# A change to a kernel

A Trainium2 kernel in raw Bass. Each change is traced through the code before it is run; then its result is given, and at the end why.

## The inputs

From the reference program:

~~~python
kernel_name = 'mk_adaln_ffn_d4_seqx_r4_1634b2'
~~~

The reference program's inputs, by name, type and shape:

~~~text
x: float32 [2, 1024, 256]
cond_8: float32 [2, 8]
L0_cond_W_up: float32 [8, 512, 256]
L0_cond_b_up: float32 [8, 512]
L0_cond_W_gate: float32 [8, 512, 256]
L0_cond_b_gate: float32 [8, 512]
L0_cond_W_down: float32 [8, 256, 512]
L0_cond_b_down: float32 [8, 256]
L0_ffn_w_q: float32 [2048, 256]
L0_ffn_keys: float32 [8, 64, 2, 128]
L0_ffn_expert_down: float32 [4096, 256]
L0_ffn_expert_up: float32 [4096, 256]
L0_ffn_norm_w: float32 [256]
L1_cond_W_base: float32 [256, 256]
L1_cond_b_base: float32 [256]
L1_cond_As: float32 [8, 16, 256]
L1_cond_Bs: float32 [8, 256, 16]
L1_ffn_base_W: float32 [256, 256]
L1_ffn_base_b: float32 [256]
L1_ffn_shared_A: float32 [16, 256]
L1_ffn_shared_B: float32 [256, 16]
L1_ffn_routed_A: float32 [6, 16, 256]
L1_ffn_routed_B: float32 [6, 256, 16]
L1_ffn_router_W: float32 [6, 256]
L1_ffn_router_b: float32 [6]
L2_cond_skill_gate: float32 [8, 256, 1024]
L2_cond_skill_up: float32 [8, 256, 1024]
L2_cond_skill_down: float32 [8, 1024, 256]
L2_cond_shared_gate: float32 [256, 1024]
L2_cond_shared_up: float32 [256, 1024]
L2_cond_shared_down: float32 [1024, 256]
L2_ffn_w_gate: float32 [768, 256]
L2_ffn_w_up: float32 [768, 256]
L2_ffn_w_down: float32 [256, 768]
L3_cond_weight: float32 [8, 256, 256]
L3_cond_mask: float32 [256, 256]
L3_cond_bias: float32 [256]
L3_ffn_in_proj_w: float32 [768, 256]
L3_ffn_in_proj_b: float32 [768]
L3_ffn_out_proj_w: float32 [256, 256]
L3_ffn_out_proj_b: float32 [256]
L3_ffn_ln1_g: float32 [256]
L3_ffn_ln1_b: float32 [256]
L3_ffn_ln2_g: float32 [256]
L3_ffn_ln2_b: float32 [256]
L3_ffn_wg: float32 [256, 8]
L3_ffn_w1: float32 [8, 256, 1024]
L3_ffn_b1: float32 [8, 1024]
L3_ffn_w2: float32 [8, 1024, 256]
L3_ffn_b2: float32 [8, 256]
~~~

## The kernel

This version passes the check below. Parts that the changes do not touch are left out, as marked.

~~~python
from contextlib import ExitStack
import concourse.bass as bass
from concourse import mybir
F32 = mybir.dt.float32
U32 = mybir.dt.uint32
ALU = mybir.AluOpType
ACT = mybir.ActivationFunctionType
AX_X = mybir.AxisListType.X
P = 128
B, S, D = 2, 1024, 256
T = B * S
C = D // P
BLK = 512
NBLK = T // BLK
BPB = S // BLK
# ... lines 16 to 18 left out
HEADS, DK, TOPK, NKEYS = 8, 128, 8, 64
NEXP = NKEYS * NKEYS
NG = 2 * HEADS
SLOTS = HEADS * TOPK
TPB = BLK // P
# ... lines 24 to 26 left out
R1 = 16
E1 = 6
R1ALL = (E1 + 1) * R1
# ... lines 30 to 34 left out
QB = 32
ROUND = 12582912.0
HD = 64
E3 = 8
FF = 1024
CAP = T // E3
class Steps:
    def __init__(self, sem, base=0):
        self.sem, self.base, self.n = sem, base, 0
    def did(self, instruction):
        instruction.then_inc(self.sem, 1)
        self.n += 1
    def settle(self, engine):
        engine.wait_ge(self.sem, self.base + self.n)
class Stage:
    def __init__(self, nc, name):
        self.nc, self.name, self.ctx = nc, name, ExitStack()
# ... lines 52 to 56 left out
    def sb(self, name, shape, dt=F32):
        return self.ctx.enter_context(self.nc.sbuf_tensor(f"{self.name}_{name}", shape, dt))
    def ps(self, name, shape):
        return self.ctx.enter_context(self.nc.psum_tensor(f"{self.name}_{name}", shape, F32))
    def sem(self, name):
        return self.ctx.enter_context(self.nc.semaphore(f"{self.name}_{name}"))
    def block(self):
        return self.ctx.enter_context(self.nc.Block())
def begin(nc, a, g):
    with Stage(nc, "begin") as st:
        sb, ps, sem = st.sb, st.ps, st.sem
# ... lines 68 to 98 left out
        cond_load, nload, ahead = sem("cond_load"), sem("nload"), sem("ahead")
        xload = [sem(f"xload{q}") for q in range(NBLK)]
# ... lines 101 to 110 left out
        blocks = [slice(q * BLK, (q + 1) * BLK) for q in range(NBLK)]
        per_round = BLK // NKEYS
        @block.sync
        def _(sp):
            def load_x(q):
                sp.dma_start(x[:, :, blocks[q]], a["x"][:, :, blocks[q]]).then_inc(xload[q], 16)
            def load_w(b):
                e = sp.value_load(g.best[0:1, b * 8:b * 8 + 1], min_val=0, max_val=E8 - 1)
                of = a["cond0"][bass.ds(e, 1), :, :].rearrange("a p n -> p (a n)")
# ... lines 120 to 222 left out
        def _(pe):
# ... lines 224 to 239 left out
            def fold(r, part):
                if part == 0:
                    pe.wait_ge(copied, r)
                c = r // 2
                for k in range(part * per_round // 2, (part + 1) * per_round // 2):
                    n = (r % 2) * per_round + k
                    mm = pe.matmul(ps_f[:, k * NKEYS:(k + 1) * NKEYS], g.wq[:, n, c * P:(c + 1) * P], g.keys[:, n, :],
                                   start=(k == 0), stop=True, skip_group_check=True)
                if part == 1:
                    mm.then_inc(folded, 1)
# ... lines 250 to 281 left out
        def _(act):
# ... lines 283 to 286 left out
            def deviation(q):
                act.wait_ge(ms_ready, q + 1)
                act.activation(ms[:], ps_v[:], ACT.Sqrt, bias=g.eps[:, 0:1]).then_inc(ms_done, 1)
            act.wait_ge(consts, 4)
            for q in range(NBLK):
                b = q // BPB
                act.wait_ge(out_load[b], 16)
                for m in range(M0):
# ... lines 295 to 298 left out
                    act.activation(su[:, m, :], ps_u[m % 2][:], ACT.Silu, bias=b_up[b][:, m:m + 1]).then_inc(su_done, 1)
# ... lines 300 to 303 left out
                for c in range(C):
                    act.wait_ge(down_ready, q * C + c + 1)
                    act.activation(xc[:, c, :], ps_d[:, c, :], ACT.Identity, bias=b_down[b][:, c:c + 1]).then_inc(xc_done, 1)
# ... lines 307 to 312 stand in the diff
PAIRS = 16
WJ = NJ
WC = 64
# ... lines 316 to 320 left out
def peer(nc, a, g):
    with Stage(nc, "peer") as st:
        sb, ps, sem = st.sb, st.ps, st.sem
# ... lines 324 to 343 left out
        codes = sb("codes", [P, 3, SLOTS])
        ps_h = [ps(f"ps_h{i}", [P, 2, PB]) for i in range(2)]
        ps_w = ps("ps_w", [P, 2, PAIRS, WJ])
# ... lines 347 to 353 stand in the diff
        a_done, beq_done, b_done = sem("a_done"), sem("beq_done"), sem("b_done")
        w_begun, w_ready, p_done, o_ready, x_done = sem("w_begun"), sem("w_ready"), sem("p_done"), sem("o_ready"), sem("x_done")
        block = st.block()
        per_tile = NG + 1 + 2 * HEADS + 3 + 1 + 2 * 3 + 1 + 2 + 1 + 2
        @block.sync
        def _(sp):
# ... lines 360 to 368 stand in the diff
                n = i * PT + t
                if t == 0:
                    pe.wait_ge(xt_done, i + 1)
# ... lines 372 to 376 left out
                mm.then_inc(sim_ready, 1)
            def turn(i, t):
# ... lines 379 to 383 left out
                pe.transpose(ps_t[0:SLOTS, P:2 * P], flat[:, P:P + SLOTS], g.ident[:]).then_inc(turned, 1)
            def act_rows(i, group):
# ... lines 386 to 392 left out
                mm.then_inc(h_ready, 1)
            def weigh(i, c):
# ... lines 395 to 399 left out
                for m in range(PAIRS):
                    for k in range(P // WC):
                        of = slice(WC * k, WC * k + WC)
# ... lines 403 to 456 left out
        def _(act):
# ... lines 458 to 472 left out
            def ahead(i, half, route=True):
# ... lines 474 to 517 left out
        def _(dve):
            def pick(i, t):
# ... lines 520 to 599 left out
            def work(i, half, first=False, last=False, route=True):
                for c in range(CHUNKS):
# ... lines 602 to 620 left out
                    dve.tensor_tensor(acts, ps_w[:].rearrange("p z m j -> p z j m"), acts, ALU.mult).then_inc(p_done, 1)
# ... lines 622 to 637 left out
            work(NPB - 1, 1, last=True, route=False)
            add_out(NPB - 2)
            add_out(NPB - 1)
            dve.wait_ge(x_done, NPB)
# ... lines 642 to 660 stand in the diff
        gate = sb("gate", [P, T // P, 8])
        g8 = sb("g8", [P, T // P, 8])
        gi = sb("gi", [P, T // P, 8], U32)
        gif = sb("gif", [P, T // P, 8])
        hot = sb("hot", [P, 2, T // P, E1])
# ... lines 666 to 786 stand in the diff
                pe.wait_ge(hw_done, q + 1)
# ... lines 788 to 810 stand in the diff
        def _(dve):
            s = Steps(vstep)
            def then(*ops):
# ... lines 814 to 839 stand in the diff
            then(dve.tensor_reduce(total[:], ex[:], AX_X, ALU.add))
            then(dve.reciprocal(inv[:], total[:]))
            then(dve.tensor_tensor(gate[:, :, 0:E1], ex[:], inv[:].unsqueeze(2).to_broadcast(all_e), ALU.mult))
            then(*[dve.max(g8[:, t, :], gate[:, t, :]) for t in range(tiles)])
            then(*[dve.max_index(gi[:, t, :], g8[:, t, :], gate[:, t, :]) for t in range(tiles)])
            then(dve.tensor_copy(gif[:], gi[:]))
            then(*[dve.tensor_tensor(hot[:, z, :, :], g.iota_a[:, 0:E1].unsqueeze(1).to_broadcast(all_e),
                                     gif[:, :, z:z + 1].to_broadcast(all_e), ALU.is_equal) for z in range(2)])
            then(dve.tensor_tensor(sparse[:], hot[:, 0, :, :], hot[:, 1, :, :], ALU.add))
            then(dve.tensor_tensor(sparse[:], sparse[:], gate[:, :, 0:E1], ALU.mult))
            then(dve.tensor_reduce(total[:], sparse[:], AX_X, ALU.add))
# ... lines 851 to 864 stand in the diff
                    weighted(q + 1)
# ... lines 866 to 880 stand in the diff
    def __init__(self, st, w):
        self.w, self.peak, self.scale, self.inv = w, st.sb("peak", [P, NQB]), st.sb("scale", [P, NQB]), st.sb("inv", [P, NQB])
        self.scaled, self.step = st.sem("four_scaled"), st.sem("four_step")
    def peaks(self, dve, i):
        part = slice(i * NQB // 4, (i + 1) * NQB // 4)
        dve.tensor_reduce(self.peak[:, part], self.w[:, part, :], AX_X, ALU.max, apply_absolute_value=True).then_inc(self.scaled, 1)
    def scales(self, dve):
        dve.wait_ge(self.scaled, 4)
        dve.tensor_scalar(self.scale[:], self.peak[:], 1.0 / 7, 1e-12, ALU.mult, ALU.max).then_inc(self.scaled, 1)
        dve.wait_ge(self.scaled, 5)
        dve.reciprocal(self.inv[:], self.scale[:]).then_inc(self.scaled, 1)
        dve.wait_ge(self.scaled, 6)
    def rounded(self, pool):
        wide = [P, NQB, QB]
        w = self.w[:]
        pool.tensor_tensor(w, w, self.inv[:].unsqueeze(2).to_broadcast(wide), ALU.mult).then_inc(self.step, 1)
        pool.wait_ge(self.step, 1)
        pool.tensor_scalar(w, w, ROUND, ROUND, ALU.add, ALU.subtract).then_inc(self.step, 1)
# ... lines 899 to 901 left out
        pool.tensor_tensor(w, w, self.scale[:].unsqueeze(2).to_broadcast(wide), ALU.mult).then_inc(self.step, 1)
        pool.wait_ge(self.step, 4)
def skills(nc, a, g):
    with Stage(nc, "skills") as st:
        sb, ps, sem = st.sb, st.ps, st.sem
# ... lines 907 to 914 left out
        ps_u = [ps(f"ps_u{i}", [P, BLK]) for i in range(2)]
        acc = [[ps(f"acc{k}{c}", [P, BLK]) for c in range(C)] for k in range(BPB)]
        ws = sb("ws", [P, E3, C * D])
# ... lines 918 to 923 stand in the diff
        d_ready, y_done = sem("d_ready"), sem("y_done")
# ... lines 925 to 930 stand in the diff
            for name, buf in (("l3_w", ws), ("l3_mask", mask), ("l3_win", g.w_in), ("l3_bin", g.b_in), ("l3_bbot", g.b_bot)):
                sp.dma_start(buf[:], a[name]).then_inc(ahead, 16)
            for b in range(B):
                for s in range(2):
                    if (b, s) == (0, 0):
                        continue
                    e = sp.value_load(g.pair_idx[0:1, b * 8 + s:b * 8 + s + 1], min_val=0, max_val=E8 - 1)
# ... lines 938 to 943 stand in the diff
            s = Steps(mixed)
            wide = [P, C * D]
            pool.wait_ge(ahead, 16 * 5)
            for b in range(B):
                for e in range(E3):
# ... lines 949 to 951 left out
                    else:
                        s.did(pool.tensor_tensor(term[:], ws[:, e, :], y, ALU.mult))
                        s.settle(pool)
                        s.did(pool.tensor_tensor(g.wb[:, b, :], g.wb[:, b, :], term[:], ALU.add))
# ... lines 956 to 961 stand in the diff
            s.settle(pool)
        @block.tensor
        def _(pe):
            pe.sem_inc(d_ready, 1)
            def down(b, j):
# ... lines 967 to 969 left out
                if j == 0:
                    pe.wait_ge(y_done, b * (BPB * C) + 1)
# ... lines 972 to 991 left out
        def _(act):
# ... lines 993 to 1004 left out
            act.wait_ge(y_done, NBLK * C + 1)
        @block.vector
        def _(dve):
# ... lines 1008 to 1020 left out
            dve.wait_ge(y_done, BPB * C + 1)
            for c in range(C):
                dve.tensor_reduce(g.y_peaks[:, c:c + 1], g.y[:, c, 0:S], AX_X, ALU.max, apply_absolute_value=True).then_inc(peaked, 1)
            for k in range(BPB):
                for c in range(C):
                    n = k * C + c
                    dve.wait_ge(y_done, BPB * C + n + 2)
                    dve.tensor_reduce(g.y_peaks[:, C + n:C + n + 1], g.y[:, c, S + k * BLK:S + (k + 1) * BLK], AX_X, ALU.max,
                                      apply_absolute_value=True).then_inc(peaked, 1)
            dve.wait_ge(peaked, C + BPB * C)
NSLOT = 5
STEPS = [(q, h) for q in range(NBLK) for h in range(MQ // 2)]
def quant_ffn(nc, a, g):
    with Stage(nc, "quant") as st:
        sb, ps, sem = st.sb, st.ps, st.sem
        wt = [g.qw[:, z * NQW:(z + 1) * NQW].rearrange("p (c i) -> p c i", c=C) for z in range(2)]
        wd = g.qw[:, 2 * NQW:3 * NQW].rearrange("p (m d) -> p m d", m=MQ)
        turned = g.qw[:].rearrange("p (r n) -> p r n", n=4 * P)
# ... lines 1039 to 1046 stand in the diff
        top = sb("top", [P, 5])
        alltop = sb("alltop", [P, 5])
        scale = sb("scale", [P, 5])
        unit = sb("unit", [P, 6])
        inv = sb("inv", [P, 5])
        ps_m = [ps(f"ps_m{i}", [P, BLK]) for i in range(5)]
        ps_w = [ps(f"ps_w{i}", [P, C, D]) for i in range(3)]
        n_ring = len(ps_m)
        vstep, spread, mm_ready, kept = sem("vstep"), sem("spread"), sem("mm_ready"), sem("kept")
        rounded, whole, sig_done, x_done, d_ready = sem("rounded"), sem("whole"), sem("sig_done"), sem("x_done"), sem("d_ready")
        loads = [sem(f"loads{i}") for i in range(NSLOT)]
        folded, w_kept = sem("folded"), sem("w_kept")
        block = st.block()
        marks = {}
# ... lines 1061 to 1068 left out
        order = (0, 1, 3, 2, 4)
        n_down = n_up + NBLK * MQ
        def part(t, i):
            q, h = STEPS[i]
# ... lines 1073 to 1078 stand in the diff
                    sp.wait_ge(folded, n - NSLOT + 1)
                for buf, name in ((w1, "l3_w1"), (w2, "l3_w2")):
                    sp.dma_start(buf[n % NSLOT][:], a[name][e][:, 2 * i:2 * i + 2, :]).then_inc(loads[n % NSLOT], 16)
        @block.vector
        def _(dve):
            s = Steps(vstep)
            def then(op):
                s.did(op)
                s.settle(dve)
# ... lines 1088 to 1110 left out
            for q in range(NBLK + 1):
# ... lines 1112 to 1115 left out
                if q > 0:
                    y = g.y[:, :, (q - 1) * BLK:q * BLK]
                    dve.wait_ge(vstep, marks["x", q - 1])
# ... lines 1119 to 1133 left out
            for i in range(len(STEPS)):
                if i + 1 < len(STEPS):
                    ints(i + 1)
                dve.wait_ge(sig_done, i + 1)
                then(dve.tensor_scalar(sig[i % 2][:], sig[i % 2][:], 65535.0 / 65536, 192.0, ALU.min, ALU.add))
                then(dve.scalar_tensor_tensor(out=part(gate, i), in0=sig[i % 2][:], scalar=192.0, in1=part(gate, i),
# ... lines 1140 to 1145 stand in the diff
            gather(3, peaks[:, 1, :])
            dve.wait_ge(kept, n_up + 2 * len(STEPS))
            peak(part(up, len(STEPS) - 1), peaks[:, 2, len(STEPS) - 1:len(STEPS)])
# ... lines 1149 to 1168 left out
            for q in range(NBLK):
                for c in range(C):
                    n = q * C + c
                    dve.wait_ge(d_ready, n + 1)
                    xs = g.x[:, c, q * BLK:(q + 1) * BLK]
                    dve.scalar_tensor_tensor(out=xs, in0=ps_m[n % n_ring][:], scalar=scale[:, 4:5], in1=xs,
                                             op0=ALU.mult, op1=ALU.add).then_inc(x_done, 1)
# ... lines 1176 to 1181 stand in the diff
            pool.wait_ge(spread, 5)
        @block.tensor
        def _(pe):
# ... lines 1185 to 1197 left out
            def fold(n):
                e, i = divmod(n, 4)
                pe.wait_ge(loads[n % NSLOT], 32 * (n // NSLOT + 1))
                if i == 0 and e >= 3:
                    pe.wait_ge(w_kept, e - 2)
                for f in range(2):
                    for c in range(C):
                        mm = pe.matmul(ps_w[e % 3][:, c, :], w1[n % NSLOT][:, f, c * P:(c + 1) * P], w2[n % NSLOT][:, f, :],
                                       start=(i == 0 and f == 0 and c == 0), stop=(i == 3 and f == 1), skip_group_check=True)
                mm.then_inc(folded, 1)
            for n, r in enumerate(first_rounds):
                turn(n, r)
            pe.wait_ge(kept, n_gate)
            for q in range(NBLK):
# ... lines 1212 to 1217 stand in the diff
            for i in range(len(STEPS)):
                for k in range(2 * i, 2 * i + 2):
# ... lines 1220 to 1225 stand in the diff
            for q in range(NBLK):
                pe.wait_ge(vstep, marks["o", 3 * q + 2])
                for c in range(C):
                    n = q * C + c
                    if n >= n_ring:
                        pe.wait_ge(x_done, n - n_ring + 1)
# ... lines 1232 to 1236 left out
        def _(act):
            def keep(n, to):
                act.wait_ge(mm_ready, n + 1)
                act.activation(to, ps_m[n % n_ring][:], ACT.Copy).then_inc(kept, 1)
# ... lines 1241 to 1243 left out
            def round_gate(i, n):
                act.wait_ge(vstep, marks["inv", n])
                if n == 3:
                    act.wait_ge(vstep, marks["gated", i])
                act.activation(part(gate, i), part(gate, i), ACT.Identity, bias=magic[:, 0:1],
                               scale=inv[:, n:n + 1]).then_inc(rounded, 1)
            def sigmoid(i):
                act.wait_ge(vstep, marks["ints", i])
                if i >= 2:
                    act.wait_ge(vstep, marks["gated", i - 2])
                act.activation(sig[i % 2][:], part(gate, i), ACT.Sigmoid, scale=scale[:, 1:2]).then_inc(sig_done, 1)
            def round_up(i):
                act.wait_ge(vstep, marks["inv", 2])
                act.activation(part(up, i), part(up, i), ACT.Identity, bias=magic[:, 0:1], scale=inv[:, 2:3]).then_inc(whole, 1)
# ... lines 1258 to 1290 left out
def attend(nc, a, g):
    with Stage(nc, "attend") as st:
        sb, ps, sem = st.sb, st.ps, st.sem
# ... lines 1294 to 1305 left out
        presets, m_ready, m_done, dy_done = sem("presets"), sem("m_ready"), sem("m_done"), sem("dy_done")
# ... lines 1307 to 1313 left out
        ahead = sem("ahead")
# ... lines 1315 to 1329 left out
        def _(pe):
# ... lines 1331 to 1339 left out
            def part(r, kind, source):
# ... lines 1341 to 1386 left out
        def _(act):
            def keep_in(n):
                b, k, m = first[n]
                act.wait_ge(m_ready, n + 1)
                act.activation(g.y[:, m, (b * BPB + k) * BLK:(b * BPB + k + 1) * BLK], ps_m[n % 4][:], ACT.Identity,
                               bias=g.b_bot[:, m:m + 1]).then_inc(m_done, 1)
            def keep(r, kind):
                for m in range(C):
# ... lines 1395 to 1398 left out
                    else:
                        act.activation(v1[:, m, r * BLK:(r + 1) * BLK], ps_m[n % 4][:], ACT.Identity,
                                       bias=b_in[:, 2 * C + m:2 * C + m + 1]).then_inc(m_done, 1)
# ... lines 1402 to 1450 left out
NT = T // P
NPAIR = NT // 2
def tail(nc, a, g, out):
    with Stage(nc, "tail") as st:
        sb, ps, sem = st.sb, st.ps, st.sem
# ... lines 1456 to 1464 left out
        logit = sb("logit", [P, NT, E3])
# ... lines 1466 to 1469 left out
        before = sb("before", [P, NT + 1, E3])
# ... lines 1471 to 1482 left out
        ps_l = [x[:, 0:2 * E3].rearrange("p (t e) -> p t e", e=E3) for x in free[0:2]]
        ps_c = [x[:, 0:4 * E3].rearrange("p (k t e) -> p k t e", k=2, e=E3) for x in free[2:4]]
        ps_z = [x[:, 0:D] for x in free[0:2]]
        ps_o = free[2][:].rearrange("p (c n) -> p c n", c=C)
        ps_h = free[3]
        bank = [ps_n[0], ps_n[1], ps_t[0], ps_t[1]]
        presets, vstep, astep, y_done, x_done = sem("presets"), sem("vstep"), sem("astep"), sem("y_done"), sem("x_done")
        spread, spread_done, n_ready, sd_done, t_ready = (
            sem("spread"), sem("spread_done"), sem("n_ready"), sem("sd_done"), sem("t_ready"))
        y1f_done, y1t_step, l_ready, counted, ex_done = (
            sem("y1f_done"), sem("y1t_step"), sem("l_ready"), sem("counted"), sem("ex_done"))
# ... lines 1494 to 1499 left out
        marks = {}
# ... lines 1501 to 1519 left out
        def _(dve):
            s = Steps(vstep)
            def then(*ops):
                for op in ops:
                    s.did(op)
                s.settle(dve)
# ... lines 1526 to 1558 left out
            def count(p):
# ... lines 1560 to 1562 left out
                of = slice(2 * p, 2 * p + 2)
# ... lines 1564 to 1567 left out
            def weigh():
                wide = [P, NT, E3]
# ... lines 1570 to 1638 left out
        def _(pe):
            def products(p):
# ... lines 1641 to 1643 left out
                for i in range(2):
                    at, to = tokens(2 * p + i), ps_n[p % 2]
# ... lines 1646 to 1658 left out
            def logits(p):
                pe.wait_ge(y1f_done, (p + 1) * C)
                if p >= 2:
                    pe.wait_ge(l_done, p - 1)
                for t in range(2 * p, 2 * p + 2):
                    for c in range(C):
                        mm = pe.matmul(ps_l[p % 2][:, t % 2, :], y1f[:, c, tokens(t)], g.wg[:, c, :], start=(c == 0), stop=(c == C - 1))
                mm.then_inc(l_ready, 1)
# ... lines 1667 to 1730 left out
        def _(act):
# ... lines 1732 to 1739 left out
            def deviation(p):
                act.wait_ge(vstep, marks["stats", 0, p])
                act.activation(sd[:, 0, 2 * p:2 * p + 2].unsqueeze(2), mv[:, 0, 2 * p:2 * p + 2, 1:2], ACT.Sqrt,
                               bias=g.eps[:, 1:2]).then_inc(sd_done, 1)
            def keep_rows(p):
                act.wait_ge(t_ready, p + 1)
                for c in range(C):
                    act.activation(y1f[:, c, tokens(2 * p, pair)], ps_t[p % 2][:, c, :], ACT.Identity,
                                   bias=g.cols[:, 2 * C + c:2 * C + c + 1], scale=g.cols[:, C + c:C + c + 1]).then_inc(y1f_done, 1)
# ... lines 1749 to 1766 left out
            act.wait_ge(vstep, marks["shifted"])
            act.activation(ex[:], ex[:], ACT.Exp).then_inc(ex_done, 1)
# ... lines 1769 to 1771 left out
            for t in range(NT):
                if t % 4 == 2 and t + 2 < NT:
                    keep_weights(t // 4 + 1)
                act.wait_ge(vstep, marks["stats", 1, t])
                act.activation(sd[:, 1, t:t + 1], mv[:, 1, t, 1:2], ACT.Sqrt, bias=g.eps[:, 1:2]).then_inc(sd2_done, 1)
# ... lines 1777 to 1785 left out
def program(nc, a, out):
    g = Held()
    with ExitStack() as ctx:
# ... lines 1789 to 1791 left out
        g.pair_idx = ctx.enter_context(nc.sbuf_tensor("all_pair_idx", [1, B * 8], U32))
        g.pair_w = ctx.enter_context(nc.sbuf_tensor("all_pair_w", [P, 2 * B], F32))
        g.ident = ctx.enter_context(nc.sbuf_tensor("all_ident", [P, P], F32))
# ... lines 1795 to 1802 stand in the diff
                g.wq = routing.enter_context(nc.sbuf_tensor("layer0_wq", [P, NG, D], F32))
                g.keys = routing.enter_context(nc.sbuf_tensor("layer0_keys", [P, NG, NKEYS], F32))
                begin(nc, a, g)
            peer(nc, a, g)
        g.y = ctx.enter_context(nc.sbuf_tensor("layers_y", [P, C, T], F32))
        g.b_bot = ctx.enter_context(nc.sbuf_tensor("layer3_b_bot", [P, C], F32))
        g.wb = ctx.enter_context(nc.sbuf_tensor("layer3_wb", [P, B, C * D], F32))
        g.w_in = ctx.enter_context(nc.sbuf_tensor("layer3_w_in", [P, C, 3 * D], F32))
        g.b_in = ctx.enter_context(nc.sbuf_tensor("layer3_b_in", [P, NQKV], F32))
        g.held = ctx.enter_context(nc.sbuf_tensor("layer3_w12", [P, 3 * NQW], F32))
# ... lines 1813 to 1818 stand in the diff
            with Stage(nc, "four") as four:
                g.four = FourBits(four, g.q4)
                g.skill = four.sb("skill", [P, SKILL])
# ... lines 1822 to 1827 left out
        g.cols = ctx.enter_context(nc.sbuf_tensor("layer3_cols", [P, 3 * C], F32))
# ... lines 1829 to 1892 left out
~~~

## The check

Each version is built for the chip and then run in the instruction-level simulator with its race detector on. The run must end, and the outputs must be finite and agree with the reference within bounds. A version can fail by a data race, a semaphore race, a deadlock, NaN or inf, wrong values, a read of memory that it has not written, or a refusal by the build. The simulator fills memory that was never written with NaN and refuses most reads of bytes that still belong to an earlier tile. The race detector takes semaphore waits and drains, with what follows from them, as order. Queue order serves between TensorE's matmuls and transposes, except in the row-tile case below; on another engine it does not order a compute instruction's write after an earlier compute instruction's read, whatever the distance. It also counts as data races, when nothing orders them, two engines on one PSUM bank and 32-partition quadrant, reads included; two matmuls from different row tiles of one tiling mode into one bank and quadrant; and two Pool instructions in which different Q7 cores both read or both write the same 16 partitions, the cores being counted from each operand's start partition. A wait on an engine's compute instruction covers its earlier compute instructions. Most reads of SBUF or PSUM bytes last written under another tensor's name are refused, padding included.

## Change 1, to the kernel above

~~~diff
--- before.py
+++ after.py
@@ -307,6 +307,16 @@
                     act.wait_ge(xc_done, q * C + c + 1)
                     act.activation(sq[:, c, :], xc[:, c, :], ACT.Square).then_inc(sq_done, 1)
             deviation(NBLK - 1)
+LOW = E1 + R1ALL
+CAT = D + LOW
+def early_views(g):
+    e = g.early
+    return {
+        "a_rows": e[:, 0:D], "b_rows": e[:, D:2 * D],
+        "w_base": e[:, 2 * D:4 * D].rearrange("p (c d) -> p c d", c=C),
+        "cat": e[:, 4 * D:4 * D + C * CAT].rearrange("p (c n) -> p c n", c=C),
+        "rb": e[0:LOW, 1772:1772 + D], "cols": e[:, 2028:2028 + 2 * C], "w_rep": e[:, 2032:2032 + B], "rbias": e[:, 2034:2034 + E1],
+    }
 PB = 256
 NPB = T // PB
 PT = PB // P
@@ -347,7 +357,7 @@
         ps_o = ps("ps_o", [P, C, PB])
         ps_s = ps("ps_s", [P, 2, BLK])
         ps_t = ps("ps_t", [P, BLK])
-        xload = sem("xload")
+        xload, early = sem("xload"), sem("early")
         xt_done, sim_ready, sim_read, vstep, seen = sem("xt_done"), sem("sim_ready"), sem("sim_read"), sem("vstep"), sem("seen")
         codes_done, turned, kept = sem("codes_done"), sem("turned"), sem("kept")
         h_ready, gelu_done = sem("h_ready"), sem("gelu_done")
@@ -360,9 +370,20 @@
             def load_x(i):
                 sp.dma_start(xin[:], a["x"][:, :, bass.ds(i * PB, PB)]).then_inc(xload, 16)
             load_x(0)
-            with sp.Fori(1, NPB) as r:
+            with sp.Fori(1, NPB - 1) as r:
                 sp.wait_ge(x_done, r)
                 load_x(r)
+            sp.wait_ge(sim_ready, NPB * PT)
+            v = early_views(g)
+            for name, buf in (("l1_a", v["a_rows"]), ("l1_b", v["b_rows"]), ("l1_w", v["w_rep"]), ("l1_wbase", v["w_base"]),
+                              ("l1_cols", v["cols"]), ("l1_basew", v["cat"][:, :, 0:D]), ("l1_rw", v["cat"][:, :, D:D + E1]),
+                              ("l1_ra", v["cat"][:, :, D + E1:CAT])):
+                sp.dma_start(buf, a[name]).then_inc(early, 16)
+            sp.dma_start(g.early[E1:LOW, 1772:1772 + D], a["l1_rb"]).then_inc(early, 16)
+            sp.dma_start(v["rbias"], a["l1_rbias"].partition_broadcast(P)).then_inc(early, 16)
+            sp.wait_ge(x_done, NPB - 1)
+            load_x(NPB - 1)
+            sp.wait_ge(early, 16 * 10)
         @block.tensor
         def _(pe):
             def scores(i, t):
@@ -642,19 +663,13 @@
 def lora(nc, a, g):
     with Stage(nc, "lora") as st:
         sb, ps, sem = st.sb, st.ps, st.sem
-        a_rows = sb("a_rows", [P, D])
-        b_rows = sb("b_rows", [P, D])
-        w_rep = sb("w_rep", [P, B])
+        v = early_views(g)
+        a_rows, b_rows, w_base, cat = v["a_rows"], v["b_rows"], v["w_base"], v["cat"]
+        rb, cols, w_rep, rbias = v["rb"], v["cols"], v["w_rep"], v["rbias"]
         b_scaled = [sb(f"b_scaled{b}", [P, D]) for b in range(B)]
-        w_base = sb("w_base", [P, C, D])
-        w_eff = [sb(f"w_eff{b}", [P, C, D]) for b in range(B)]
-        cols = sb("cols", [P, 2 * C])
-        base_w = sb("base_w", [P, C, D])
-        ra = sb("ra", [P, C, R1ALL])
-        rb = sb("rb", [R1ALL, D])
-        rw = sb("rw", [P, C, E1])
-        rbias = sb("rbias", [P, E1])
-        xl = sb("xl", [P, C, T])
+        lifted = [sb(f"lifted{b}", [P, C, D]) for b in range(B)]
+        joined = [sb(f"joined{b}", [P, C, CAT]) for b in range(B)]
+        off = sb("off", [P, C + 1])
         logit = sb("logit", [P, T // P, E1])
         peak = sb("peak", [P, T // P])
         ex = sb("ex", [P, T // P, E1])
@@ -666,121 +681,105 @@
         sparse = sb("sparse", [P, T // P, E1])
         total = sb("total", [P, T // P])
         inv = sb("inv", [P, T // P])
-        wide = sb("wide", [P, T // P, R1ALL])
-        hs = sb("hs", [R1ALL, T])
-        hw = [sb(f"hw{i}", [R1ALL, BLK]) for i in range(2)]
+        wide = sb("wide", [P, T // P, LOW])
+        hs = sb("hs", [LOW, T])
+        hw = [sb(f"hw{i}", [LOW, BLK]) for i in range(2)]
         ps_a = ps("ps_a", [P, C, BLK])
         ps_l = ps("ps_l", [P, T // P, 8])
         ps_h = ps("ps_h", [P, BLK])
         ps_o = [ps(f"ps_o{i}", [P, C, BLK]) for i in range(2)]
-        b1 = sb("b1", [P, FF // P * E3])
-        b2 = sb("b2", [E3, D])
-        w2 = [sb(f"w2_{i}", [P, FF // P, D]) for i in range(3)]
-        pick = sb("pick", [P, E3, E3])
-        part = sb("part", [P, E3, D])
-        n_f = FF // P
-        bias_loads, picks, b_step, summed = sem("bias_loads"), sem("picks"), sem("b_step"), sem("summed")
-        w2_loads = [sem(f"w2_loads{i}") for i in range(3)]
-        loads, presets, ahead, q_load = sem("loads"), sem("presets"), sem("ahead"), sem("q_load")
-        scaled, fold_ready, w_done = sem("scaled"), sem("fold_ready"), sem("w_done")
-        xl_ready, xl_done, l_ready, ex_done = sem("xl_ready"), sem("xl_done"), sem("l_ready"), sem("ex_done")
-        h_ready, hs_done, vstep = sem("h_ready"), sem("hs_done"), sem("vstep")
+        presets, ahead, q_load = sem("presets"), sem("ahead"), sem("q_load")
+        scaled, lift_ready, lift_done = sem("scaled"), sem("lift_ready"), sem("lift_done")
+        off_ready, off_done, join_ready, join_done = sem("off_ready"), sem("off_done"), sem("join_ready"), sem("join_done")
+        l_ready, ex_done, h_ready, hs_done, vstep = sem("l_ready"), sem("ex_done"), sem("h_ready"), sem("hs_done"), sem("vstep")
         wide_done, w_ready, hw_done, o_ready, x_done = sem("wide_done"), sem("w_ready"), sem("hw_done"), sem("o_ready"), sem("x_done")
         block = st.block()
-        names = ["l1_a", "l1_b", "l1_w", "l1_wbase", "l1_cols", "l1_basew", "l1_ra", "l1_rb", "l1_rw"]
-        bufs = [a_rows, b_rows, w_rep, w_base, cols, base_w, ra, rb, rw]
-        n_loads = 16 * (len(names) + 1)
         tiles = T // P
         all_e = [P, tiles, E1]
         blocks = [slice(q * BLK, (q + 1) * BLK) for q in range(NBLK)]
+        low_bank = [ps_h[:], ps_a[:, 0, :], ps_a[:, 1, :], ps_h[:]]
+        out_bank = [ps_o[0], ps_o[1], ps_a, ps_o[0]]
         @block.sync
         def _(sp):
-            for name, buf in zip(names, bufs):
-                sp.dma_start(buf[:], a[name]).then_inc(loads, 16)
-            sp.dma_start(rbias[:], a["l1_rbias"].partition_broadcast(P)).then_inc(loads, 16)
-            sp.dma_start(b1[:], a["l3_b1"]).then_inc(bias_loads, 16)
-            sp.dma_start(b2[:], a["l3_b2"]).then_inc(bias_loads, 16)
-            for e in range(3):
-                sp.dma_start(w2[e][:], a["l3_w2"][e]).then_inc(w2_loads[e], 16)
+            sp.dma_start(g.q4[:].rearrange("p n q -> p (n q)"), a["q_w"]).then_inc(q_load, 16)
             e = sp.value_load(g.pair_idx[0:1, 0:1], min_val=0, max_val=E8 - 1)
             sp.dma_start(g.skill[:], a["skills"][bass.ds(e, 1), :, :].rearrange("a p n -> p (a n)")).then_inc(ahead, 16)
-            sp.dma_start(g.q4[:].rearrange("p n q -> p (n q)"), a["q_w"]).then_inc(q_load, 16)
-            for e in range(3, E3):
-                sp.wait_ge(b_step, (e - 2) * n_f)
-                sp.dma_start(w2[e % 3][:], a["l3_w2"][e]).then_inc(w2_loads[e % 3], 16)
             sp.wait_ge(ahead, 16)
         @block.gpsimd
         def _(pool):
+            pool.memset(rb[0:E1, :], 0.0).then_inc(presets, 1)
             pool.memset(gate[:], -1.0).then_inc(presets, 1)
             pool.memset(wide[:], 1.0).then_inc(presets, 1)
-            pool.wait_ge(presets, 2)
-            pool.memset(pick[:], 0.0).then_inc(picks, 1)
-            pool.wait_ge(picks, 1)
-            for e in range(E3):
-                pool.memset(pick[:, e, e:e + 1], 1.0).then_inc(picks, 1)
-            pool.wait_ge(picks, E3 + 1)
+            pool.wait_ge(presets, 3)
         @block.tensor
         def _(pe):
-            def fold(b):
+            def lift(b):
                 pe.wait_ge(scaled, b + 1)
-                if b > 0:
-                    pe.wait_ge(w_done, b)
-                for c in range(C):
-                    mm = pe.matmul(ps_a[:, c, 0:D], a_rows[:, c * P:(c + 1) * P], b_scaled[b][:], start=True, stop=True)
-                mm.then_inc(fold_ready, 1)
-            def mapped(q):
                 for m in range(C):
-                    if q > 0:
-                        pe.wait_ge(xl_done, (q - 1) * C + m + 1)
+                    pe.matmul(ps_o[b][:, m, 0:D], b_scaled[b][:, m * P:(m + 1) * P], a_rows, start=True, stop=False)
                     for c in range(C):
-                        mm = pe.matmul(ps_a[:, m, :], w_eff[q // BPB][:, c, m * P:(m + 1) * P], g.x[:, c, blocks[q]],
-                                       start=(c == 0), stop=(c == C - 1))
-                    mm.then_inc(xl_ready, 1)
+                        mm = pe.matmul(ps_o[b][:, m, c * P:(c + 1) * P], w_base[:, c, m * P:(m + 1) * P], g.ident[:],
+                                       start=False, stop=(c == C - 1))
+                mm.then_inc(lift_ready, 1)
+            def offsets():
+                for k, (i, n) in enumerate(((0, P), (P, P), (D, LOW))):
+                    for m in range(C):
+                        mm = pe.matmul(ps_h[0:n, k:k + 1], cat[:, m, i:i + n], cols[:, m:m + 1], start=(m == 0), stop=(m == C - 1))
+                mm.then_inc(off_ready, 1)
+            def join(b):
+                to = (ps_a, ps_o[0])[b]
+                pe.wait_ge(lift_done, b + 1)
+                for c in range(C):
+                    for m in range(C):
+                        mm = pe.matmul(to[:, c, 0:CAT], lifted[b][:, m, c * P:(c + 1) * P], cat[:, m, :], start=(m == 0), stop=(m == C - 1))
+                mm.then_inc(join_ready, 1)
+            def low(q):
+                pe.wait_ge(join_done, max(q // BPB + 1, 1))
+                if q == 0:
+                    pe.wait_ge(off_done, 1)
+                if q == NBLK - 1:
+                    pe.wait_ge(hs_done, 1)
+                for c in range(C):
+                    mm = pe.matmul(low_bank[q][0:LOW, :], joined[q // BPB][:, c, D:CAT], g.x[:, c, blocks[q]], start=(c == 0), stop=(c == C - 1))
+                mm.then_inc(h_ready, 1)
             def logits(q):
-                pe.wait_ge(xl_done, q * C + C)
+                pe.wait_ge(hs_done, q + 1)
                 for t in range(q * TPB, (q + 1) * TPB):
-                    for c in range(C):
-                        mm = pe.matmul(ps_l[:, t, 0:E1], xl[:, c, t * P:(t + 1) * P], rw[:, c, :],
-                                       start=(c == 0), stop=(c == C - 1))
+                    mm = pe.matmul(ps_l[:, t, 0:E1], hs[:, t * P:(t + 1) * P], g.ident[0:LOW, 0:E1], start=True, stop=True)
                 mm.then_inc(l_ready, 1)
-            def lowered(q):
-                if q > 0:
-                    pe.wait_ge(hs_done, q)
-                for c in range(C):
-                    mm = pe.matmul(ps_h[0:R1ALL, :], ra[:, c, :], xl[:, c, blocks[q]], start=(c == 0), stop=(c == C - 1))
-                mm.then_inc(h_ready, 1)
             def base(q):
-                if q >= 2:
-                    pe.wait_ge(x_done, (q - 1) * C)
+                if q == 0:
+                    pe.wait_ge(join_done, B)
+                if q == 2:
+                    pe.wait_ge(hs_done, 3)
+                if q == 3:
+                    pe.wait_ge(x_done, C)
                 for m in range(C):
                     for c in range(C):
-                        pe.matmul(ps_o[q % 2][:, m, :], base_w[:, c, m * P:(m + 1) * P], xl[:, c, blocks[q]],
+                        pe.matmul(out_bank[q][:, m, :], joined[q // BPB][:, c, m * P:(m + 1) * P], g.x[:, c, blocks[q]],
                                   start=(c == 0), stop=False)
             def spread(q):
                 if q > 0:
                     pe.wait_ge(hw_done, q)
                 for t in range(TPB):
-                    mm = pe.matmul(ps_h[0:R1ALL, t * P:(t + 1) * P], wide[:, q * TPB + t, :], g.ident[:], start=True, stop=True)
+                    mm = pe.matmul(ps_h[0:LOW, t * P:(t + 1) * P], wide[:, q * TPB + t, :], g.ident[:], start=True, stop=True)
                 mm.then_inc(w_ready, 1)
-            pe.wait_ge(loads, n_loads)
             for b in range(B):
-                fold(b)
-            pe.wait_ge(w_done, B)
-            mapped(0)
-            for q in range(NBLK):
-                if q + 1 < NBLK:
-                    mapped(q + 1)
-                logits(q)
-                lowered(q)
-            for q in range(2):
+                lift(b)
+            offsets()
+            for b in range(B):
+                join(b)
+            low(0)
+            low(1)
+            logits(0)
+            low(2)
+            logits(1)
+            low(3)
+            logits(2)
+            logits(3)
+            for q in range(3):
                 base(q)
-            pe.wait_ge(picks, E3 + 1)
-            pe.wait_ge(xl_done, NBLK * C)
-            for e in range(E3):
-                pe.wait_ge(b_step, (e + 1) * n_f)
-                mm = pe.matmul(ps_a[0:E3, 0, 0:D], pick[:, e, :], part[:, e, :], start=(e == 0), stop=(e == E3 - 1))
-            mm.then_inc(summed, 1)
-            pe.wait_ge(hs_done, NBLK)
+            pe.wait_ge(presets, 3)
             pe.wait_ge(wide_done, 1)
             spread(0)
             for q in range(NBLK):
@@ -788,23 +787,19 @@
                 if q + 1 < NBLK:
                     spread(q + 1)
                 for m in range(C):
-                    mm = pe.matmul(ps_o[q % 2][:, m, :], rb[:, m * P:(m + 1) * P], hw[q % 2][:], start=False, stop=True)
+                    mm = pe.matmul(out_bank[q][:, m, :], rb[:, m * P:(m + 1) * P], hw[q % 2][:], start=False, stop=True)
                 mm.then_inc(o_ready, 1)
-                if q + 2 < NBLK:
-                    base(q + 2)
+                if q == 1:
+                    base(3)
         @block.scalar
         def _(act):
-            act.wait_ge(loads, n_loads)
-            def keep_mapped(q):
-                for m in range(C):
-                    act.wait_ge(xl_ready, q * C + m + 1)
-                    act.activation(xl[:, m, blocks[q]], ps_a[:, m, :], ACT.Identity, bias=cols[:, m:m + 1]).then_inc(xl_done, 1)
-            keep_mapped(0)
+            for b in range(B):
+                act.wait_ge(join_ready, b + 1)
+                act.activation(joined[b][:], (ps_a, ps_o[0])[b][:, :, 0:CAT], ACT.Copy).then_inc(join_done, 1)
+            act.wait_ge(off_done, 1)
             for q in range(NBLK):
-                if q + 1 < NBLK:
-                    keep_mapped(q + 1)
                 act.wait_ge(h_ready, q + 1)
-                act.activation(hs[:, blocks[q]], ps_h[0:R1ALL, :], ACT.Copy).then_inc(hs_done, 1)
+                act.activation(hs[:, blocks[q]], low_bank[q][0:LOW, :], ACT.Identity, bias=off[0:LOW, C:C + 1]).then_inc(hs_done, 1)
             act.wait_ge(vstep, 3)
             act.activation(ex[:], logit[:], ACT.Exp).then_inc(ex_done, 1)
         @block.vector
@@ -814,26 +809,17 @@
                 for op in ops:
                     s.did(op)
                 s.settle(dve)
-            dve.wait_ge(presets, 2)
-            dve.wait_ge(loads, n_loads)
             for b in range(B):
-                dve.tensor_scalar(b_scaled[b][:], b_rows[:], w_rep[:, b:b + 1], 2.0, ALU.mult, ALU.mult).then_inc(scaled, 1)
+                dve.tensor_scalar(b_scaled[b][:], b_rows, w_rep[:, b:b + 1], 2.0, ALU.mult, ALU.mult).then_inc(scaled, 1)
             for b in range(B):
-                dve.wait_ge(fold_ready, b + 1)
-                dve.tensor_tensor(w_eff[b][:], ps_a[:, :, 0:D], w_base[:], ALU.add).then_inc(w_done, 1)
-            dve.wait_ge(bias_loads, 32)
-            for e in range(E3):
-                dve.wait_ge(w2_loads[e % 3], 16 * (e // 3 + 1))
-                for f in range(n_f):
-                    bias = b1[:, f * E3 + e:f * E3 + e + 1]
-                    if f == 0:
-                        dve.tensor_scalar(part[:, e, :], w2[e % 3][:, f, :], bias, None, ALU.mult).then_inc(b_step, 1)
-                    else:
-                        dve.wait_ge(b_step, e * n_f + f)
-                        dve.scalar_tensor_tensor(out=part[:, e, :], in0=w2[e % 3][:, f, :], scalar=bias, in1=part[:, e, :],
-                                                 op0=ALU.mult, op1=ALU.add).then_inc(b_step, 1)
+                dve.wait_ge(lift_ready, b + 1)
+                dve.tensor_copy(lifted[b][:], ps_o[b][:, :, 0:D]).then_inc(lift_done, 1)
+            dve.wait_ge(off_ready, 1)
+            dve.tensor_tensor(off[:, 0:C], ps_h[:, 0:C], cols[:, C:2 * C], ALU.add).then_inc(off_done, 1)
+            dve.tensor_copy(off[0:LOW, C:C + 1], ps_h[0:LOW, C:C + 1]).then_inc(off_done, 1)
+            dve.wait_ge(presets, 3)
             dve.wait_ge(l_ready, NBLK)
-            then(dve.tensor_tensor(logit[:], ps_l[:, :, 0:E1], rbias[:].unsqueeze(1).to_broadcast(all_e), ALU.add))
+            then(dve.tensor_tensor(logit[:], ps_l[:, :, 0:E1], rbias.unsqueeze(1).to_broadcast(all_e), ALU.add))
             then(dve.tensor_reduce(peak[:], logit[:], AX_X, ALU.max))
             then(dve.tensor_tensor(logit[:], logit[:], peak[:].unsqueeze(2).to_broadcast(all_e), ALU.subtract))
             dve.wait_ge(ex_done, 1)
@@ -851,14 +837,14 @@
             then(dve.tensor_scalar(total[:], total[:], 1e-6, None, ALU.add))
             then(dve.reciprocal(inv[:], total[:]))
             then(dve.tensor_tensor(sparse[:], sparse[:], inv[:].unsqueeze(2).to_broadcast(all_e), ALU.mult))
-            dve.tensor_copy(wide[:, :, 0:E1 * R1].rearrange("p t (e r) -> p t e r", r=R1),
+            dve.tensor_copy(wide[:, :, E1:E1 + E1 * R1].rearrange("p t (e r) -> p t e r", r=R1),
                             sparse[:].unsqueeze(3).to_broadcast([P, tiles, E1, R1])).then_inc(wide_done, 1)
             def weighted(q):
                 dve.wait_ge(w_ready, q + 1)
                 dve.wait_ge(hs_done, q + 1)
                 if q >= 2:
                     dve.wait_ge(o_ready, q - 1)
-                dve.tensor_tensor(hw[q % 2][:], ps_h[0:R1ALL, :], hs[:, blocks[q]], ALU.mult).then_inc(hw_done, 1)
+                dve.tensor_tensor(hw[q % 2][:], ps_h[0:LOW, :], hs[:, blocks[q]], ALU.mult).then_inc(hw_done, 1)
             weighted(0)
             for q in range(NBLK):
                 if q + 1 < NBLK:
@@ -866,15 +852,13 @@
                 dve.wait_ge(o_ready, q + 1)
                 for m in range(C):
                     xs = g.x[:, m, blocks[q]]
-                    dve.scalar_tensor_tensor(out=xs, in0=ps_o[q % 2][:, m, :], scalar=cols[:, C + m:C + m + 1], in1=xs,
+                    dve.scalar_tensor_tensor(out=xs, in0=out_bank[q][:, m, :], scalar=off[:, m:m + 1], in1=xs,
                                              op0=ALU.add, op1=ALU.add).then_inc(x_done, 1)
                 if q == 0:
                     dve.wait_ge(q_load, 16)
                 g.four.peaks(dve, q)
             g.four.scales(dve)
-            dve.wait_ge(summed, 1)
-            dve.tensor_tensor(g.c12[:], ps_a[0:E3, 0, 0:D], b2[:], ALU.add).then_inc(x_done, 1)
-            dve.wait_ge(x_done, NBLK * C + 1)
+            dve.wait_ge(x_done, NBLK * C)
 NQW = C * Q2
 NQB = 3 * NQW // QB
 class FourBits:
@@ -918,6 +902,11 @@
         mask = sb("mask", [P, C * D])
         term = sb("term", [P, C * D])
         warm = sb("warm", [P, 2])
+        b1 = sb("b1", [P, FF // P * E3])
+        n_f = FF // P
+        w2 = [ws[:, 4 * i:4 * i + 4, :].rearrange("p f (h d) -> p (f h) d", d=D) for i in range(2)]
+        bias_load = sem("bias_load")
+        w2_loads = [sem(f"w2_loads{i}") for i in range(2)]
         ahead, mixed, peaked = sem("ahead"), sem("mixed"), sem("peaked")
         wload = [sem(f"wload{i}") for i in range(3)]
         g_ready, u_ready, gelu_done, hid_done = sem("g_ready"), sem("u_ready"), sem("gelu_done"), sem("hid_done")
@@ -925,6 +914,7 @@
         block = st.block()
         plan = [(s, k, m) for s in range(3) for k in range(BPB) for m in range(M2)]
         n_b = len(plan)
+        n_mix, n_bias = B * 2 * E3, 2 * n_f - 1
         @block.sync
         def _(sp):
             sp.sem_inc(wload[0], 16)
@@ -938,6 +928,11 @@
                     sp.wait_ge(d_ready, b * n_b + 1)
                     sp.dma_start(w[s][:], a["skills"][bass.ds(e, 1), :, :].rearrange("a p n -> p (a n)")).then_inc(wload[s], 16)
                 sp.dma_start(w[2][:], a["skill_shared"]).then_inc(wload[2], 16)
+                if b == 0:
+                    sp.dma_start(b1[:], a["l3_b1"]).then_inc(bias_load, 16)
+                    for e in range(E3):
+                        sp.wait_ge(mixed, n_mix + max(e - 1, 0) * n_bias)
+                        sp.dma_start(w2[e % 2][:], a["l3_w2"][e]).then_inc(w2_loads[e % 2], 16)
         @block.gpsimd
         def _(pool):
             g.four.rounded(pool)
@@ -956,6 +951,20 @@
                     s.settle(pool)
                 s.did(pool.tensor_tensor(g.wb[:, b, :], g.wb[:, b, :], mask[:], ALU.mult))
                 s.settle(pool)
+            assert s.n == n_mix
+            pool.wait_ge(bias_load, 16)
+            for e in range(E3):
+                pool.wait_ge(w2_loads[e % 2], 16 * (e // 2 + 1))
+                for f in range(n_f):
+                    of = [P, D]
+                    bias = b1[:, f * E3 + e:f * E3 + e + 1].to_broadcast(of)
+                    if f == 0:
+                        s.did(pool.tensor_tensor(g.part[:, e, :], w2[e % 2][:, f, :], bias, ALU.mult))
+                    else:
+                        s.did(pool.tensor_tensor(term[:, 0:D], w2[e % 2][:, f, :], bias, ALU.mult))
+                        s.settle(pool)
+                        s.did(pool.tensor_tensor(g.part[:, e, :], g.part[:, e, :], term[:, 0:D], ALU.add))
+                    s.settle(pool)
             s.did(pool.memset(warm[:, 0:1], 0.0))
             s.settle(pool)
             s.did(pool.partition_all_reduce(warm[:, 1:2], warm[:, 0:1], P, bass.bass_isa.ReduceOp.max))
@@ -1039,8 +1048,11 @@
         four = g.held
         up = sb("up", [P, MQ, T])
         gate = sb("gate", [P, MQ, T])
-        sig = [sb(f"sig{i}", [P, 2, BLK]) for i in range(2)]
-        w1 = [sb(f"w1_{i}", [P, 2, D]) for i in range(NSLOT)]
+        sig = [g.part[:, 4 * i:4 * i + 4, :].rearrange("p (m z) d -> p m (z d)", m=2) for i in range(2)]
+        w1 = [g.early[:, 2 * D * i:2 * D * (i + 1)].rearrange("p (f d) -> p f d", f=2) for i in range(4)] + [sb("w1_4", [P, 2, D])]
+        pick = sb("pick", [P, E3, E3])
+        b2 = sb("b2", [E3, D])
+        picks, b2_load, summed = sem("picks"), sem("b2_load"), sem("summed")
         w2 = [sb(f"w2_{i}", [P, 2, D]) for i in range(NSLOT)]
         magic = sb("magic", [P, 2])
         peaks = sb("peaks", [P, 4, len(STEPS)])
@@ -1073,6 +1085,7 @@
             return t[:, 2 * h:2 * h + 2, q * BLK:(q + 1) * BLK]
         @block.sync
         def _(sp):
+            sp.dma_start(b2[:], a["l3_b2"]).then_inc(b2_load, 16)
             for n in range(4 * E3):
                 e, i = divmod(n, 4)
                 if n >= NSLOT:
@@ -1140,6 +1153,11 @@
                                               op0=ALU.subtract, op1=ALU.mult))
                 marks["gated", i] = s.n
                 peak(part(gate, i), peaks[:, 1, i:i + 1])
+                if i == 2:
+                    dve.wait_ge(b2_load, 16)
+                    dve.wait_ge(summed, 1)
+                    s.did(dve.tensor_tensor(g.c12[:], ps_w[2][0:E3, 0, :], b2[:], ALU.add))
+                    marks["c12"] = s.n
                 if i > 0:
                     dve.wait_ge(kept, n_up + 2 * i)
                     peak(part(up, i - 1), peaks[:, 2, i - 1:i])
@@ -1176,6 +1194,11 @@
             dve.wait_ge(x_done, NBLK * C)
         @block.gpsimd
         def _(pool):
+            pool.memset(pick[:], 0.0).then_inc(picks, 1)
+            pool.wait_ge(picks, 1)
+            for e in range(E3):
+                pool.memset(pick[:, e, e:e + 1], 1.0).then_inc(picks, 1)
+            pool.wait_ge(picks, E3 + 1)
             for n in order:
                 pool.wait_ge(vstep, marks["top", n])
                 pool.partition_all_reduce(alltop[:, n:n + 1], top[:, n:n + 1], P, bass.bass_isa.ReduceOp.max).then_inc(spread, 1)
@@ -1212,6 +1235,10 @@
                 pe.wait_ge(vstep, marks["x", q])
                 for m in range(MQ):
                     project(n_gate + q * MQ + m, 1, q, m)
+            pe.wait_ge(picks, E3 + 1)
+            for e in range(E3):
+                mm = pe.matmul(ps_w[2][0:E3, 0, :], pick[:, e, :], g.part[:, e, :], start=(e == 0), stop=(e == E3 - 1))
+            mm.then_inc(summed, 1)
             for n, r in enumerate(other_rounds):
                 turn(n_other + n, r)
             pe.wait_ge(kept, n_other + 3)
@@ -1220,6 +1247,7 @@
                     project(n_up + k, 0, k // MQ, k % MQ)
                 if i % 3 != 2:
                     fold(i - i // 3)
+            pe.wait_ge(vstep, marks["c12"])
             for n in range(8, 4 * E3):
                 fold(n)
             pe.wait_ge(kept, n_down)
@@ -1795,8 +1823,9 @@
         g.mean_w = ctx.enter_context(nc.sbuf_tensor("all_mean_w", [P, P], F32))
         g.eps = ctx.enter_context(nc.sbuf_tensor("all_eps", [P, 2], F32))
         g.iota_a = ctx.enter_context(nc.sbuf_tensor("all_iota_a", [P, P], F32))
+        g.early = ctx.enter_context(nc.sbuf_tensor("all_early", [P, C * NG * NKEYS], F32))
+        g.key_map = g.early[:].rearrange("p (c n) -> p c n", c=C)
         with ExitStack() as layer:
-            g.key_map = layer.enter_context(nc.sbuf_tensor("layer0_key_map", [P, C, NG * NKEYS], F32))
             g.down = layer.enter_context(nc.sbuf_tensor("layer0_down", [P, C, NEXP], F32))
             g.up = layer.enter_context(nc.sbuf_tensor("layer0_up", [P, NJ, D], F32))
             with ExitStack() as routing:
@@ -1813,6 +1842,7 @@
         g.w12 = g.held[:, 0:C * E3 * D].rearrange("p (c e d) -> p c e d", c=C, e=E3)
         g.q4 = g.held[:].rearrange("p (n q) -> p n q", q=QB)
         g.c12 = ctx.enter_context(nc.sbuf_tensor("layer3_c12", [E3, D], F32))
+        g.part = ctx.enter_context(nc.sbuf_tensor("layer3_part", [P, E3, D], F32))
         g.y_peaks = ctx.enter_context(nc.sbuf_tensor("layers_y_peaks", [P, C + BPB * C], F32))
         with ExitStack() as layer:
             g.qw = layer.enter_context(nc.sbuf_tensor("layer2_qw", [P, 3 * NQW], F32))
~~~

### Trace

1. The diff, in order:
 - Helper `early_views`: slices of `g.early`, 2048 fp32 columns.
 - `peer`: new semaphore `early`; the last `load_x` moves behind ten loads.
 - `lora` buffers: eight views replace tensors; adds `lifted`, `joined`, `off`; `wide`, `hs`, `hw` become LOW wide; bias work removed.
 - `lora` sync and pool: fewer loads; memset of `rb[0:E1]`; `presets` reaches 3.
 - `lora` tensor: `lift`, `offsets`, `join`, `low`; `low_bank` and `out_bank` reuse `ps_a` and `ps_h`.
 - `lora` scalar and vector: joins kept, `off` formed, `hs` gets a bias; `off_done` is new.
 - `skills`: `b1`, `w2` views of `ws`, Pool bias sums into `g.part`.
 - `quant_ffn`: `sig` in `g.part`, four `w1` slots in `g.early`, `pick`, `b2`, `summed`, `marks["c12"]`.
 - `program`: `g.early` and `g.part` live longer; `key_map` is a view.

2. `early_views` sizes. LOW = 6 + 112 = 118 and CAT = 256 + 118 = 374. `cat` runs from 1024 to 1024 + 748 = 1772, `rb` to 2028, `cols` to 2032, `w_rep` to 2034, `rbias` to 2040. The tensor has 2 * 16 * 64 = 2048 columns. The views are disjoint and inside it, and all bytes carry one name, `all_early`.

3. `peer` loads. Can `sp.wait_ge(sim_ready, NPB * PT)` hang, since `load_x(7)` now comes after it? NPB = 8 and PT = 2, so the target is 16. Before the change `load_x(7)` waited for `x_done` 7. The printed vector tail runs `work(NPB - 1, 1, ...)` before `add_out(NPB - 2)`, so the seventh output addition appears to follow the last block's work, which needs that block's scores. On that reading the scores do not need the last `xin` load. `Fori(1, NPB - 1)` gives r = 1 to 6, then block 7 is loaded explicitly. Bodies of `add_out` and `ahead` are left out; the printed order supports no cycle.

4. Do the ten loads overwrite `key_map` too early? The score matmuls increment `sim_ready`, and 16 covers all of them. The DMA count is 8 + 2 = 10, matching `16 * 10`. `rb` rows 6 to 117 come by DMA, rows 0 to 5 from `pool.memset(rb[0:E1, :], 0.0)`, and the tensor engine waits for `presets` 3 before the first use of `rb`.

5. `lift`. For b = 0, m = 0, the first matmul starts `ps_o[0][:, 0, 0:256]` with `b_scaled.T @ a_rows`; two more add the transposed `w_base` halves into columns 0:128 and 128:256 with start=False. This is the transpose of the former `w_eff`. Only the last carries `stop`. DVE copies after `lift_ready` b + 1, and `join(b)` waits for `lift_done` b + 1.

6. `join(1)` writes `ps_o[0]`. Its old content was read by the first `lifted` copy, which `lift_done` 2 covers. `join(0)` uses `ps_a`. ACT copies both after `join_ready`, and `low(1)` to `ps_a[:, 0, :]` follows `low(0)`'s `join_done` 1 wait, so the first copy is out. `base(0)` waits for `join_done` 2 before `ps_o[0]` is rewritten.

7. `offsets`. Three groups go to `ps_h` columns 0, 1 and 2, each started and closed in turn; the Trainium skill's PSUM page says that a start clears bits over the bank but not the data, so the earlier columns survive. One `off_ready` increment follows the last matmul.

8. The consumer is on DVE:
 `dve.tensor_tensor(off[:, 0:C], ps_h[:, 0:C], ...).then_inc(off_done, 1)` and then
 `dve.tensor_copy(off[0:LOW, C:C + 1], ps_h[0:LOW, C:C + 1]).then_inc(off_done, 1)`.
 So `off_done` is 1 after the first and 2 only after the copy of column 2. Who waits for 2? PE `low(0)` has `pe.wait_ge(off_done, 1)`; ACT has `act.wait_ge(off_done, 1)`. No other wait on `off_done` is printed, and the pieces of `lora` where these stand are shown whole.

9. Does another chain cover the copy? `low(0)` also waits for `join_done` 1, from ACT, which depends on `join_ready`, PE and `lift_done`; all come from DVE work before the `off` pair. The value 1 covers the `tensor_tensor` and earlier DVE instructions, not the later copy. `low(0)` writes `low_bank[0]`, which is `ps_h[0:118, :]`, the bank and quadrants from which the copy still reads column 2. The read of PSUM and the TensorE write have no order.

10. The same gap reaches SBUF. ACT's first `hs` activation takes `bias=off[0:LOW, C:C + 1]`, exactly the copy's output. Its waits are `off_done` 1 and `h_ready` 1; `h_ready` 1 comes from `low(0)`, which itself waited only for 1. So the write of `off` column 2 and this read are unordered.

11. `low(3)` reuses `ps_h` after `hs_done` 1, `base(2)` takes `ps_a` after `hs_done` 3, and `base(3)` takes `ps_o[0]` after `x_done` 2. In `spread(0)`, `ps_h` was last read by the fourth `hs`: `logits(3)` waits for `hs_done` 4 before it.

12. `wide` columns 6 to 101 receive the expert weights and the rest stay one; zeros in `rb[0:6]` cancel the logit rows. `logits` reads rows 0 to 5 of `hs` through `g.ident`.

13. `skills`: `w2` slot e % 2 is refilled at `mixed` n_mix + (e - 1) * n_bias. For e = 2 that is the end of e = 0, 15 steps with n_f = 8. This closes.

14. `quant_ffn`: the in-loop folds and `for n in range(8, ...)` fit 12 steps, so `ps_w[2]` is first folded at n = 8, after `marks["c12"]`. Whether `sigmoid(0)` follows the pick matmuls' read of `g.part` depends on ACT lines left out. Space totals cannot be formed from the printed lines.

15. Weighing: the `off_done` gap of steps 8 to 10 stands on every schedule as missing order, both on the `ps_h` bank and on `off`. It is met in `lora`, before the later stages. A build refusal could come sooner, but nothing printed shows one. The forecast is a data race.

Verdict before the run: it fails with a data race (chance of passing: 4 in 100).

### Result

The version failed with a data race.

~~~text
PsumBankConflict: PSUM bank conflict (core 0): PE WRITE(lora_ps_h) and the earlier DVE READ(lora_ps_h) both use PSUM bank 3, partitions 0-31, and nothing orders them: the earlier instruction is DVE instruction #1318 and engine PE is only synchronized with DVE instructions through #1317.
Prior Instruction I-7264 : DVE TensorCopy out=[dt.float32@lora_off_set+2:[[3, 118], [1, 1]]] in=[dt.float32@lora_ps_h_set+2:[[512, 118], [1, 1]]]  update:S[lora_off_done]++1
Current Instruction I-7153 :  PE Matmult wait:S[lora_off_done]>=1 out=[dt.float32@lora_ps_h_set:[[512, 118], [1, 512]]] in=[dt.float32@all_x_set:[[4096, 128], [1, 512]], dt.float32@lora_joined0_set+256:[[748, 128], [1, 118]]] start_tensor_calc=True stop_tensor_calc=False tile_size=(128, 128) tile_position=(0, 0) 
~~~

## Trying a fix

Steps 8 to 10 found this fault. The prior DVE #1318 is the `tensor_copy` reading `lora_ps_h` column 2; PE is synchronized only through #1317, because `low(0)` waits for `off_done` 1. Both that wait and the equal one on ACT, whose `bias` is the copy's output, have to count 2.

~~~diff
--- before.py
+++ after.py
@@ -737,5 +737,5 @@
                 pe.wait_ge(join_done, max(q // BPB + 1, 1))
                 if q == 0:
-                    pe.wait_ge(off_done, 1)
+                    pe.wait_ge(off_done, 2)
                 if q == NBLK - 1:
                     pe.wait_ge(hs_done, 1)
@@ -797,5 +797,5 @@
                 act.wait_ge(join_ready, b + 1)
                 act.activation(joined[b][:], (ps_a, ps_o[0])[b][:, :, 0:CAT], ACT.Copy).then_inc(join_done, 1)
-            act.wait_ge(off_done, 1)
+            act.wait_ge(off_done, 2)
             for q in range(NBLK):
                 act.wait_ge(h_ready, q + 1)
~~~

The two DVE instructions on `off` each add one, so 2 is reached and covers the copy's read of `ps_h` and its write of `off`. Neither instruction needs `low(0)` or the `hs` activations, so no cycle arises. The remaining risk is a fault hidden behind this one, foremost in `quant_ffn`, where `sig` shares `g.part` with the pick matmuls and the deciding ACT lines are left out. A pass is more likely than not. Chance of passing: 76 in 100.

The patched version passed the check.

The run confirms that the reported pair is now ordered and that the check finds no other fault behind it; the patched version was not run on a chip. The patch cures the fault and keeps all of the change. The cause says both waits "have to count 2": PE's has to, but ACT's is already covered through `h_ready`, so that hunk is redundant, and neither was tested alone. The `quant_ffn` risk rested on left-out ACT lines.

## Why change 1 failed

The check decides it: a wait on a compute instruction covers the counted instruction and that engine's earlier compute instructions, and two engines on one PSUM bank and quadrant need order, reads included. Before the change no DVE read of `ps_h` preceded its first write, and ACT's bias `cols` came by DMA under `n_loads`.

A chip is exposed (not run): the Trainium skill's PSUM page says that hardware does not arbitrate such accesses but raises `PSUM_COLLISION`, with wrong data read. The matmul could also overwrite column 2 before the copy reads it.

The trace in hindsight. The forecast was right. Steps 8 and 9 decided it by counting `off_done` against its two increments and ruling out the `join_done` chain, and they hold. Step 10's second pair, the ACT bias read, is real by the code but not named in the message; PE's wait for 2 orders it as well. Step 3 rested partly on the left-out `add_out` and `ahead`, and step 14 on left-out ACT lines and an inferred 12 steps. The patched version differs from the failing one only in the two waits, so the check found no hang, space refusal or race in those places.

To carry over. When two instructions of one engine each increment a semaphore and a consumer reuses the bank or reads the result of the second, count the increments and check that the wait, or another chain of waits, covers the last one whose operands matter.
